# A change to a kernel

A Trainium2 kernel in raw Bass. Each change is traced through the code before it is run; then its result is given, and at the end why.

## The inputs

From the reference program:

~~~python
kernel_name = 'mk_flamingo_gated_d4_seqx_r8_6b1b33'
~~~

The reference program's inputs, by name, type and shape:

~~~text
x: float32 [4, 256, 256]
ctx_2048: float32 [4, 512, 256]
mask_BxS2_ik0: int32 [4, 512]
mask_BxS2_bk0: bool [4, 512]
g_xattn: float32 [4]
g_ffn: float32 [4]
L0_xattn_Wq: float32 [256, 256]
L0_xattn_bq: float32 [256]
L0_xattn_Wk: float32 [256, 256]
L0_xattn_bk: float32 [256]
L0_xattn_Wv: float32 [256, 256]
L0_xattn_bv: float32 [256]
L0_xattn_Wo: float32 [256, 256]
L0_xattn_bo: float32 [256]
L0_xattn_ln_gamma: float32 [256]
L0_xattn_ln_beta: float32 [256]
L0_xattn_residual_scale: float32 []
L0_ffn_gate_w: float32 [8, 256]
L0_ffn_w_gate: float32 [8, 256, 176]
L0_ffn_w_up: float32 [8, 256, 176]
L0_ffn_w_down: float32 [8, 176, 256]
L0_ffn_shgate_w: float32 [256]
L0_ffn_shw_gate: float32 [256, 352]
L0_ffn_shw_up: float32 [256, 352]
L0_ffn_shw_down: float32 [352, 256]
L1_ffn_router_w: float32 [256, 8]
L1_ffn_shared_gate: float32 [256, 256]
L1_ffn_shared_up: float32 [256, 256]
L1_ffn_shared_down: float32 [256, 256]
L1_ffn_w_gate: float32 [8, 256, 128]
L1_ffn_w_up: float32 [8, 256, 128]
L1_ffn_w_down: float32 [8, 128, 256]
L2_xattn_wq: float32 [256, 256]
L2_xattn_bq: float32 [256]
L2_xattn_wkv: float32 [512, 256]
L2_xattn_bkv: float32 [512]
L2_xattn_wp: float32 [256, 256]
L2_xattn_bp: float32 [256]
L2_ffn_up_weight: float32 [1024, 256]
L2_ffn_down_weight: float32 [256, 1024]
L2_ffn_up_scale: float32 [1024]
L2_ffn_down_scale: float32 [256]
L2_ffn_output_scale: float32 [1]
L3_xattn_context_lens: int32 [1]
L3_xattn_Wq: float32 [256, 256]
L3_xattn_bq: float32 [256]
L3_xattn_gq: float32 [256]
L3_xattn_Wk: float32 [256, 256]
L3_xattn_bk: float32 [256]
L3_xattn_gk: float32 [256]
L3_xattn_Wv: float32 [256, 256]
L3_xattn_bv: float32 [256]
L3_xattn_Wk_img: float32 [256, 256]
L3_xattn_bk_img: float32 [256]
L3_xattn_gk_img: float32 [256]
L3_xattn_Wv_img: float32 [256, 256]
L3_xattn_bv_img: float32 [256]
L3_xattn_Wo: float32 [256, 256]
L3_xattn_bo: float32 [256]
L3_ffn_gate_w: float32 [16, 256]
L3_ffn_w1: float32 [16, 352, 256]
L3_ffn_w2: float32 [16, 256, 176]
L3_ffn_shared_w1: float32 [704, 256]
L3_ffn_shared_w2: float32 [256, 352]
~~~

## The kernel

This version passes the check below. Parts that the changes do not touch are left out, as marked.

~~~python
from contextlib import ExitStack
import numpy as np
import concourse.bass as bass
from concourse import mybir
F32 = mybir.dt.float32
F32R = mybir.dt.float32r
I32 = mybir.dt.int32
U8 = mybir.dt.uint8
ACT = mybir.ActivationFunctionType
ALU = mybir.AluOpType
AX = mybir.AxisListType
P = 128
D = 256
KC = D // P
B = 4
S = 256
M = 512
T = B * S // P
QT = S // P
KT = M // P
NH = 16
HD = D // NH
NP = NH // 2
G = NH // 4
VW = HD + 1
IMG = 257
HALF = 512
# ... lines 28 to 34 left out
FFN = [dict(E=8, K=2, H=176, HS=352), dict(E=8, K=2, H=128, HS=256), None,
       dict(E=16, K=6, H=176, HS=352)]
# ... lines 37 to 43 stand in the diff
BIAS = {(0, WV): 0, (0, WO): 1, (2, WV): 2, (3, WV): 3, (3, WO): 4,
        (3, WQ): 5, (3, WK): 6, (3, WKI): 7, (3, WVI): 8}
NB = 5
R3_Q, R3_K, R3_KI, R3_MIX = range(4)
ACC_DONE = {2: 2 * T, 3: 3 * T}
FIRST_BUFFER = {0: 1, 2: 0, 3: 1}
# ... lines 50 to 56 stand in the diff
        3: ("ot", "oe", "wo", "wd")}
HOOKS = [{0: [("late", "ot"), ("late", "oe")], 1: [("late", "wo")], 2: [("late", "wd"), ("late", "wr")],
# ... lines 59 to 99 left out
RING_A = {0: (5,), 2: (2, 3, 5), 3: (2, 3)}
RING_B = {0: (3, 6, 7), 2: (6, 7), 3: (5, 6, 7)}
# ... lines 102 to 161 left out
    def at(pos, *step):
        if step in led:
            pos = -20000 + led.index(step)
        put.append((pos, len(put), step))
# ... lines 166 to 186 left out
        for part in range(PARTS):
# ... lines 188 to 214 left out
FILLS_A = ("dt", "wo")
# ... lines 216 to 219 left out
def emptied(blk, fill):
    name, b = (fill + (0,))[0:2]
    rest = fill[2:]
    if name == "ft":
        return "f_lo", b + 1
# ... lines 225 to 231 stand in the diff
        return "lo_done", ("ke", b) + rest
    if name == "tk":
# ... lines 234 to 251 left out
class Plan:
    def __init__(self, blk):
        self.blk, self.steps = blk, order(blk)
# ... lines 255 to 259 left out
        for kind, names in raised.items():
# ... lines 261 to 269 left out
        first = [st for some in led.values() for st in some]
        assert first == self.steps[:len(first)], blk
        self.steps = self.steps[len(first):len(self.steps) - len(self.late)]
        self.bank, self.before, self.left = {}, {}, {}
# ... lines 274 to 276 left out
        for st in first:
            if st[0] in FILLS_A + FILLS_B:
                ring = SECOND_SUMS if st in early else FIRST_SUMS
                bank = self.bank[st] = ring[turn.get(ring, 0) % 2]
                turn[ring] = turn.get(ring, 0) + 1
# ... lines 282 to 288 stand in the diff
        for st in self.steps + self.late:
            if st[0] in FILLS_A + ("mx",) + FILLS_B + FILLS_F:
                ring = RING_A[blk] if st[0] in FILLS_A + ("mx",) else RING_B[blk]
                if st in self.late:
                    ring = LATE_BANKS
# ... lines 294 to 302 left out
        last = {}
        for st in [st for some in self.lead.values() for st in some] + self.steps + self.late:
# ... lines 305 to 309 left out
def flamingo(nc, a, out):
    first = -(-nc.sbuf_base // 64) * 64
    top = [0]
    def at(name, offset, shape, dt=F32):
        return nc.alloc_sbuf_tensor_at(name, shape, dt, offset=first + offset)
# ... lines 315 to 339 left out
    PREG = region(24576)
    probs = at("probs", PREG, [P, 3, 2, 4, S])
# ... lines 342 to 347 stand in the diff
    w_hi = sb("w_hi", [P, 6, KC, D], F32R)
    WL = region(12288)
    w_lo = at("w_lo", WL, [P, 6, KC, D], F32R)
    w_raw = at("w_raw", WL, [P, 6, KC, D])
    w2_nat = at("w2_nat", WL + 4 * 2048, [P, 2, KC, D])
    w2_spread = at("w2_spread", WL, [P, 2, D])
    SREG = region(12288)
# ... lines 355 to 364 left out
    gate_raw = sb("gate_raw", [P, KC, 16])
    gate_hi = sb("gate_hi", [P, KC, 16], F32R)
    OREG = region(8192)
    o_t = at("o_t", OREG, [P, G, 2 * S])
# ... lines 369 to 375 stand in the diff
        ff_tensors.append({
            "xn": at(f"ff_xn{i}", SREG, [P, 4, D]),
            "xh": [at(f"ff_xh{i}{h}", k + 4096 * (h + 1), [P, KC, HALF], F32R) for h in range(2)],
            "xl": [at(f"ff_xl{i}", k + 12288, [P, KC, HALF], F32R), xl_second],
# ... lines 380 to 420 left out
    psum_cm = nc.psum_tensor("psum", [P, 8, 512], F32)
    ctx = ExitStack()
    psum = ctx.enter_context(psum_cm)
    sems = {}
# ... lines 425 to 427 left out
        return sems[name]
# ... lines 429 to 434 stand in the diff
        peak = blk != 0
        if kind in plans[blk].total:
# ... lines 437 to 442 left out
        if (kind, blk) not in counted:
            counted[kind, blk] = sum(attention_events(kind, g) for g in (0, 2, 3) if g < blk)
        return counted[kind, blk]
    ATTENTION_EVENTS = (
# ... lines 447 to 459 stand in the diff
    CHAINS = ["dve", "pool"]
# ... lines 461 to 471 left out
    def then(ins, kind):
        ins.then_inc(sems[kind], 1)
    def passes(eng, dst, lhs, rhs, start=True, stop=True, groups=KC):
        pairs = [(i, j) for i in range(len(lhs)) for j in range(len(rhs)) if i + j < 2]
        n = 0
        for k in range(groups):
            for i, j in pairs:
                last = eng.matmul(dst, lhs[i](k), rhs[j](k), start=start and n == 0,
                                  stop=stop and n == groups * len(pairs) - 1, skip_group_check=True)
                n += 1
        return last
# ... lines 483 to 491 left out
    def attention(blk):
# ... lines 493 to 495 left out
        plan = plans[blk]
        steps = plan.steps
# ... lines 498 to 501 left out
        def w(eng, kind, n):
            if kind[:2] == "f_":
                ff_wait(eng, blk, kind, n)
            elif n > 0:
                eng.wait_ge(sems[kind], n + before_attention("pw" if kind[:2] == "pw" else kind, blk))
# ... lines 507 to 510 left out
        class Run:
# ... lines 512 to 524 left out
            def late(self, name, i=None):
                some = [st for st in plan.late if st[0] == name]
                for st in some if i is None else some[i:i + 1]:
                    self.do(st)
        def wait_bank(eng, st):
            if st in plan.before:
                kind, n = plan.before[st]
                if kind[:2] == "f_" and st in led:
                    ff_wait(eng, blk - 1, kind, n)
# ... lines 534 to 542 left out
        def parts(mat, cols=slice(0, D)):
            p = [lambda c: w_hi[:, mat, c, cols], lambda c: w_lo[:, mat, c, cols]]
            return p[:1] if blk == 2 and mat in (WQ, WO) else p
        def add_bias(eng, dst, mat, m=P, stop=True):
# ... lines 547 to 562 left out
        def pe(eng):
# ... lines 564 to 760 left out
            def begin():
                if blk:
                    wait(eng, "f_acc", ACC_DONE[blk])
            return Run(do, begin)
        def act(eng, between={}):
# ... lines 766 to 768 left out
            def keys_hi(st):
                _, b, i = st
                if b and i == 0:
                    eng.wait_ge(sems["d_kw"], written(b - 1))
                if blk and b == 0 and i == 0:
                    ff_wait(eng, blk - 1, *(("f_xt", 2 * KC) if two else ("f_ct", 2)))
# ... lines 775 to 782 left out
            def queries_hi(st):
                b = st[1]
# ... lines 785 to 791 stand in the diff
                fill = ("q", b)
# ... lines 793 to 800 left out
            def squares(st):
                _, b, i = st
# ... lines 803 to 809 left out
            def values_of(st):
                _, b, i = st
# ... lines 812 to 815 left out
                def put(slot, kts, scale=1.0):
                    src = bank(fill)[:, kts[0] * D:(kts[-1] + 1) * D].rearrange("p (s h c) -> p s h c", c=HD, h=NH)
# ... lines 818 to 826 left out
            def maxima_turned(st):
                _, b, ph = st
# ... lines 829 to 834 left out
            def exponentials(c, u):
# ... lines 836 to 847 left out
                src = psum[:, score_banks[n % len(score_banks)], :]
# ... lines 849 to 861 left out
            def do(st):
# ... lines 863 to 880 left out
                elif st[0] == "fe":
                    w(eng, "st_full", UNITS_OF_BATCH * (B - 1))
                    ff_parts[blk].turned_hi(eng, 0, st[1], plan.bank["ft", st[1]])
# ... lines 884 to 890 stand in the diff
                if two:
                    for v_buf in range(2):
                        eng.activation(values[:, v_buf, 2, 0:NH * VW].rearrange("p (h c) -> p h c", c=VW)[:, :, HD],
                                       is_img[:, 2:3].to_broadcast([P, NH]), ACT.Copy)
            return Run(do, begin)
        def pool_root(eng, n, src, dst, width, times=None):
# ... lines 897 to 902 left out
        def pool(eng, between={}):
            def move(dst, src, name):
                eng.dma_start(dst, src).then_inc(sems[name], 16)
# ... lines 906 to 908 left out
            def constant_rows(b):
                for m in range(2):
                    r, n = 64 * m + AUG, HD - 1 if two else HD
                    src = a["aug_k"][layer, 0:n].rearrange("r (one c) -> r one c", one=1)
                    move(kst[buf(b)][r:r + n, :, :], src.to_broadcast([n, NP, M]), f"d_au{buf(b)}")
                    if two:
                        src = kept.rearrange("(r one) c -> r (one c)", r=1).rearrange("r (one c) -> r one c", one=1)
                        move(kst[buf(b)][r + n:r + HD, :, :], src.to_broadcast([1, NP, M]), f"d_au{buf(b)}")
            def keys_in(b, ph):
# ... lines 918 to 920 left out
                for m in range(2):
                    src = kd[b, m, :, :, pairs, :].rearrange("s r j c -> (s r) j c")
                    move(kst[buf(b)][64 * m:64 * m + AUG, pairs, :], src, f"d_r{buf(b)}{ph}")
            def queries_in(b, ph):
# ... lines 925 to 930 left out
                for m in range(2):
                    src = qd[b, m, 0:slots, :, pairs, :].rearrange("s r j c -> (s r) j c")
# ... lines 933 to 970 left out
            def begin():
                if blk:
                    wait(eng, "f_acc", ACC_DONE[blk])
                    zero_stack(eng, qst[buf(1)])
            return Run(do, begin)
        def dve(eng, between={}):
# ... lines 977 to 999 left out
            def ln(st):
# ... lines 1001 to 1006 stand in the diff
                for qt in range(QT):
# ... lines 1008 to 1022 left out
            def mean_square(st):
                _, b, i = st
# ... lines 1025 to 1028 left out
            def normal(st):
                _, b, i = st
                fill = ("q", b) if i == 2 else ("kp", b, i)
                if blk == 2 and b == 0:
                    eng.wait_ge(sems["d_rows2"], 32)
                if two:
                    w(eng, "pw_out", root_of[("ms", b, i)])
                    if b == 0:
                        eng.wait_ge(sems["d_rows3a"], 48)
                        if i:
                            eng.wait_ge(sems["d_rows3"], 32)
# ... lines 1040 to 1058 left out
            def keys_lo(st):
                _, b, i = st
# ... lines 1061 to 1064 left out
                else:
                    cols = slice(2 * P * i, 2 * P * (i + 1))
# ... lines 1067 to 1117 left out
            def divide(st):
# ... lines 1119 to 1132 left out
                spread = inv.rearrange("p (h one) -> p h one", one=1).to_broadcast([P, NH, HD])
# ... lines 1134 to 1143 left out
            def finish(st):
# ... lines 1145 to 1156 left out
                for qt in range(QT):
                    src = bank(fill)[:, qt * S:(qt + 1) * S]
# ... lines 1159 to 1166 left out
                if blk == 0:
                    eng.wait_ge(sems["d_rows0"], 32)
# ... lines 1169 to 1201 left out
            def do(st):
# ... lines 1203 to 1211 left out
                elif st[0] == "fe":
                    if st[1] == 0:
                        w(eng, "st_full", UNITS_OF_BATCH * (B - 1))
                    if st[1] == 0 and blk != 2:
                        eng.wait_ge(sems["d_qw"], written(B - 1))
                        ff_parts[blk].clear(eng)
# ... lines 1218 to 1225 stand in the diff
                    normal(st)
                elif st[0] in ("ke", "te"):
# ... lines 1228 to 1249 left out
        def sp(eng, first_weights, between={}):
            def move(dst, src, name):
                eng.dma_start(dst, src).then_inc(sems[name], 16)
# ... lines 1253 to 1280 left out
    def counts(f, kind):
        n = 2 * TILES[f]
        if kind in ("f_gf", "f_hm", "f_hh", "f_hr", "f_dd", "f_w1h", "f_w2h"):
            return n
        if kind in ("f_xt", "f_hi", "f_lo"):
            return 2 * KC
        if kind in ("f_xn", "f_acc"):
            return T
        if kind in ("f_pin", "f_pout"):
            return 2
        if kind in ("f_d0", "f_d1"):
# ... lines 1292 to 1305 stand in the diff
        def __init__(self, f):
            self.f, self.sign = f, f == 2
            self.E, self.K = (0, 0) if self.sign else (FFN[f]["E"], FFN[f]["K"])
# ... lines 1309 to 1311 left out
        def w(self, eng, kind, n):
            ff_wait(eng, self.f, kind, n)
        def root(self, eng, h):
            self.w(eng, "f_pin", h + 1)
            then(eng.tensor_tensor(rstd[:, 4:8], ve[:, 4:8], half_neg[:, 4:8], ALU.pow), "f_pout")
# ... lines 1317 to 1323 left out
            then(eng.tensor_scalar(ve[:, 4:8], mv[:, 4:8, 1], LN_EPS, None, ALU.add), "f_pin")
# ... lines 1325 to 1339 left out
        def turned_hi(self, eng, h, c, bank):
            self.w(eng, "f_xt", KC * h + c + 1)
            then(eng.activation(self.tensors["xh"][h][:, c, :], psum[:, bank, :], ACT.Copy), "f_hi")
            if h == 0 and c == 1 and not self.sign:
                eng.wait_ge(sems["d_gate"], 16 * (ROUTED.index(self.f) + 1))
# ... lines 1345 to 1347 left out
            then(eng.tensor_tensor(self.tensors["xl"][h][:, c, :], psum[:, bank, :],
                                   self.tensors["xh"][h][:, c, :].bitcast(F32), ALU.subtract), "f_lo")
# ... lines 1350 to 1353 left out
        def logits(self, eng, h, bank):
            xh, xl, n = self.tensors["xh"][h], self.tensors["xl"][h], self.EL
            self.w(eng, "f_lo", KC * (h + 1))
            self.w(eng, "f_gl", 1)
            for t in range(4):
                cols = slice(t * P, (t + 1) * P)
                last = passes(eng, psum[:, bank, t * n:(t + 1) * n],
                              [lambda c: xh[:, c, cols], lambda c: xl[:, c, cols]],
                              [lambda c: gate_hi[:, c, 0:n], lambda c: gate_lo[:, c, 0:n]])
            then(last, "f_rt")
# ... lines 1364 to 1370 stand in the diff
        def exponentials(self, eng, h, bank):
            ts = slice(4 * h, 4 * h + 4)
            self.w(eng, "f_re", h + 1)
# ... lines 1374 to 1376 left out
        def route(self, eng, h, part, bank):
            E, K = self.E, self.K
            ts = slice(4 * h, 4 * h + 4)
            def dl(ins):
                link(eng, "dve", ins)
            def spread(i):
# ... lines 1383 to 1390 stand in the diff
            elif part == 1:
                self.w(eng, "f_ree", h + 1)
                dl(eng.tensor_reduce(rt_s[:, 1, ts], p_, AX.X, ALU.add))
# ... lines 1394 to 1413 left out
        def turn_weights(self, eng, h, bank):
            EC = self.EC
            self.w(eng, "f_cb", h + 1)
# ... lines 1417 to 1430 stand in the diff
        blocks = a[f"ff{f}"]
        sign = f == 2
        tiles = TILES[f]
        N = 2 * tiles
        ff = part.tensors
        ff_s, ff_h, ff_hh, ff_hl = ff["s"], ff["h"], ff["hh"], ff["hl"]
# ... lines 1437 to 1441 left out
        at = {n: list(names) for n, names in HOOKS[f].items()}
        for n, some in LEADS.get(f + 1, {}).items():
            assert n <= N - 2 and (n >= tiles + 2 or all(st[0] != "ln" for st in some))
            at.setdefault(n, []).append(("lead", n))
        B1, B2 = 2, 3
        def steps(step, first, last, hooks=None):
            n = first
            if hooks:
                while n <= min(max(hooks), last):
                    step(n, n % 2, n, n // 2)
                    hooks.get(n, lambda: None)()
                    n += 1
            pairs = (last - n + 1) // 2
            n0 = n
            if pairs > 1:
                with step.eng.Fori(0, pairs) as i:
                    step(i * 2 + n0, n0 % 2, n0, i + n0 // 2)
                    step(i * 2 + (n0 + 1), (n0 + 1) % 2, n0, i + (n0 + 1) // 2)
                n += 2 * pairs
            while n <= last:
                step(n, n % 2, n, n // 2)
                n += 1
# ... lines 1464 to 1467 left out
        def half_of(some):
            return some // tiles
# ... lines 1470 to 1480 left out
        def program(eng, body, does):
            hooks = hooked(eng, does)
            step = Step(eng, body)
# ... lines 1484 to 1489 left out
        def pe(eng, heads=None, lead=None):
            def gate(n, slot, h):
                w(eng, "f_w1h" if sign else "f_w1r", n + 1)
                w(eng, "f_hm" if sign else "f_sd", n - 1)
                lhs = [wcols(ff_wh, BG, slot)] + ([] if sign else [wcols(ff_wl, BG, slot)])
# ... lines 1495 to 1508 stand in the diff
                c0 = SD if sign else BD
                rhs = [lambda c: ff_wh[:, slot, c0:c0 + D]]
                if not sign:
                    rhs.append(lambda c: ff_wl[:, slot, 2 * D:3 * D])
                for t in range(4):
                    cols = slice(t * P, (t + 1) * P)
# ... lines 1515 to 1517 left out
            def bank_left(eng, bank):
                if f != 1:
                    kind, n = plans[f].left[bank]
                    if kind[:2] == "f_":
                        w(eng, kind, n)
                    else:
                        eng.wait_ge(sems[kind], n + before_attention(kind, f))
# ... lines 1525 to 1530 left out
            w(eng, "f_lo", KC)
# ... lines 1532 to 1555 stand in the diff
                    for bank in SECOND_SUMS:
                        kind, count = plan.lead_left[bank]
                        eng.wait_ge(sems[kind], count + before_attention(kind, f + 1))
# ... lines 1559 to 1565 stand in the diff
        def loaded(eng, slot, j):
            eng.wait_ge(sems[f"d_fu{slot}"], (j + (ff_before(f, f"f_d{slot}") + 1)) * 16)
        def loaded_down(eng, slot, j):
            eng.wait_ge(sems[f"d_fd{slot}"], (j + (ff_before(f, f"f_d{slot}") + 1)) * 16)
        def act(eng, heads=None, lead=None):
# ... lines 1571 to 1576 left out
            def split_up(n, slot, j):
                loaded(eng, slot, j)
                if sign:
                    w(eng, "f_hm", n - 1)
                    w(eng, "f_gf", n - 1)
# ... lines 1582 to 1588 stand in the diff
                loaded_down(eng, slot, j)
                w(eng, "f_dd", n - 1)
                c0 = SD if sign else BD
                then(eng.activation(ff_wh[:, slot, c0:c0 + D], raw(n, slot)[:, c0:c0 + D],
                                    ACT.Sign if sign else ACT.Copy), "f_w2h")
            def silu(n, slot):
                w(eng, "f_gf", n + 1)
                w(eng, "f_hm", n - 1)
# ... lines 1597 to 1603 stand in the diff
            split_down(0, 0, 0)
# ... lines 1605 to 1607 left out
            if not sign:
                silu(0, 0)
                silu(1, 1)
            hooks.get(0, lambda: None)()
            split_up(2, 0, 1)
# ... lines 1613 to 1624 stand in the diff
        def pool(eng, heads=None, lead=None, extra=None):
            def lo_up(n, slot):
                w(eng, "f_w1h", n + 1)
                then(eng.tensor_tensor(ff_wl[:, slot, 0:2 * D], raw(n, slot)[:, 0:2 * D],
                                       ff_wh[:, slot, 0:2 * D].bitcast(F32), ALU.subtract), "f_w1r")
            def lo_down(n, slot):
# ... lines 1631 to 1636 stand in the diff
            if sign:
# ... lines 1638 to 1641 left out
            lo_up(0, 0)
# ... lines 1643 to 1668 stand in the diff
                w(eng, "f_hr", n - 1)
                then(eng.tensor_scalar(ff_h[:, slot, :], psum[:, GATE_BANKS[slot], :], fscale[:, slot:slot + 1], 0.0,
                                       ALU.mult, ALU.max), "f_hm")
            def half_lo(n, slot):
                w(eng, "f_hh", n + 1)
                then(eng.tensor_tensor(ff_hl[:, slot, :], ff_h[:, slot, :], ff_hh[:, slot, :].bitcast(F32),
                                       ALU.subtract), "f_hr")
            def add(e, h):
                w(e, "f_dd", tiles * (h + 1))
                if sign:
                    e.wait_ge(sems["d_down"], 16)
                for t in range(4 * h, 4 * h + 4):
# ... lines 1681 to 1684 left out
                    else:
                        ins = e.scalar_tensor_tensor(xt_, acc(t), g_all[:, 4 + f:5 + f], xt_, ALU.mult, ALU.add)
                    then(ins, "f_acc")
            does = {"clear": lambda e: part.clear(e),
# ... lines 1689 to 1695 stand in the diff
            hooks.get(0, lambda: None)()
            if sign:
                relu(0, 0)
                relu(1, 1)
# ... lines 1700 to 1709 stand in the diff
                if sign:
# ... lines 1711 to 1717 stand in the diff
            w(eng, "f_acc", T)
        pieces = ((0, SD), (SD, SW)) if sign else ((0, BD), (BD, BW))
        def load_tile(eng, n, tile, slot):
            for name, free, (c0, c1) in zip("ud", ("f_w1h", "f_w2h") if sign else ("f_w1r", "f_w2r"), pieces):
                if not isinstance(n, int) or n > 3:
                    w(eng, free, n - 1)
                elif n > 1:
                    if f != 1:
                        attention_over(eng, f, "o_full")
                    eng.wait_ge(sems[f"d_f{name}{slot}"], 16 * (ff_before(f, f"f_d{slot}") + 1))
                eng.dma_start(raw(n, slot)[:, c0:c1], blocks[bass.ds(tile, 1), :, c0:c1].rearrange(
                    "one p c -> p (one c)")).then_inc(sems[f"d_f{name}{slot}"], 16)
# ... lines 1730 to 1742 stand in the diff
            wait(eng, "c_lo", b)
            for c in range(KC):
# ... lines 1745 to 1777 left out
        def ahead(name):
            if name == "diag":
                ff_wait(eng, 0, "f_acc", 4)
# ... lines 1781 to 1797 left out
        def main():
            eng.wait_ge(sems["f_acc"], T)
# ... lines 1800 to 1864 left out
    def memory_dve(eng):
# ... lines 1866 to 1892 left out
        def ahead(name):
            if name == "scale":
                eng.wait_ge(sems["d_w2n"], 16)
# ... lines 1896 to 1925 left out
            elif name == "mask":
                eng.wait_ge(sems["d_mask1"], 16)
# ... lines 1928 to 1984 left out
    ff = [feed_forward(f) for f in range(4)]
    block = ctx.enter_context(nc.Block())
    @block.sync
    def _(eng):
        def load(dst, src, name):
            eng.dma_start(dst, src).then_inc(sems[name], 16)
# ... lines 1991 to 2018 left out
        def rows_of_queries():
            for b in range(B):
                src = a["aug_q"].rearrange("r (one c) -> r one c", one=1)
# ... lines 2022 to 2025 left out
        heads(0, ff[0][5], {("qw", 0): rest, ("qw", 1): more, ("qw", 3): rows_of_queries}).main()
# ... lines 2027 to 2032 stand in the diff
        for i, m in enumerate((WK, WV)):
            load(w_raw[:, m], a["w2"][:, m - 1], "d_w2")
            ff[0][4](eng, 8 + i, 8 + i)
# ... lines 2036 to 2047 left out
        eng.wait_ge(sems["f_acc"], T)
        ff[1][5](eng, 0)
        ff[1][5](eng, 2)
        ff_wait(eng, 0, "f_gl", 1)
        load(gate_raw[:, :, :], a["gate1"], "d_gate")
        eng.wait_ge(sems["d_rows3a"], 32)
# ... lines 2054 to 2059 stand in the diff
        ff[1][4](eng, 14, 2 * TILES[1] - 1)
        heads2.send("qw")
# ... lines 2062 to 2076 left out
        heads3 = heads(3, ff[3][5])
        heads3.send("kw")
        heads3.send("qw")
# ... lines 2080 to 2085 stand in the diff
            eng.wait_ge(sems["f_acc"], 3 * T + t + 1)
            load(out_rows[t], x[:, t, :], "d_out")
        eng.wait_ge(sems["d_out"], 16 * T)
    @block.gpsimd
    def _(eng):
# ... lines 2091 to 2093 left out
        def start():
            eng.wait_ge(sems["xn_done"], 1)
            then(eng.memset(bias_raw[:, :, :], 0.0), "z_done")
            for dst, src in ((mask_i[:, :], a["mask_keys"]), (lens_i[:, :], a["lens"].to_broadcast([P, 1])),
# ... lines 2098 to 2100 left out
                eng.dma_start(dst, src).then_inc(sems["d_small"], 16)
            link(eng, "pool", eng.memset(values[:, :, :, :], 0.0))
            for buf in range(2):
                one = values[:, buf, 0:4, 0:NH * VW].rearrange("p s (h c) -> p s h c", c=VW)[:, :, :, HD]
                eng.memset(one, 1.0)
            eng.wait_ge(sems["d_ident"], 48)
# ... lines 2107 to 2116 left out
        def weights2(i):
            eng.wait_ge(sems["d_w2"], 32)
# ... lines 2119 to 2135 left out
    def _(eng):
# ... lines 2137 to 2142 left out
        def values_matrix():
            context(1)
            w_part(WV)
            eng.wait_ge(sems["d_bias"], 80)
            then(eng.activation(bias[:, :, :], bias_raw[:, :, :], ACT.Copy), "bias_h")
            eng.wait_ge(sems["v_init"], 1)
        def others():
            context(2)
            context(3)
            eng.wait_ge(sems["d_small"], 16 * 5)
# ... lines 2153 to 2158 left out
        eng.wait_ge(sems["d_ident"], 48)
# ... lines 2160 to 2171 left out
    def _(eng):
# ... lines 2173 to 2179 left out
        eng.wait_ge(sems["d_ident"], 48)
# ... lines 2181 to 2188 left out
        def context(b):
            eng.wait_ge(sems["ct_h"], b + 1)
            cols = slice(b * M, (b + 1) * M)
# ... lines 2192 to 2207 left out
        def masks():
            eng.wait_ge(sems["d_small"], 16 * 5)
# ... lines 2210 to 2214 left out
            eng.wait_ge(sems["d_bias"], 80)
# ... lines 2216 to 2235 left out
    def _(eng):
# ... lines 2237 to 2248 left out
def kernel(**inputs):
# ... lines 2250 to 2254 left out
    def tiles_of(f, gate, up, down):
        n, spec = TILES[f], FFN[f]
        out = np.zeros((n, P, BW), np.float32)
# ... lines 2258 to 2273 stand in the diff
    turned = np.array([(2 * j + m) * HD + r for m in range(2) for r in range(HD) for j in range(NP)])
    arrays = {}
    arrays["x"] = v["x"].reshape(B * S, D)
# ... lines 2277 to 2312 left out
        arrays[name] = v[name]
    for name in ("L2_xattn_bq", "L3_xattn_gq", "L3_xattn_gk", "L3_xattn_gk_img"):
        arrays[name] = v[name][turned]
    gate0 = np.concatenate([v["L0_ffn_gate_w"].T, v["L0_ffn_shgate_w"][:, None]], 1)
    for f, m in ((0, gate0), (1, v["L1_ffn_router_w"]), (3, v["L3_ffn_gate_w"].T)):
        arrays[f"gate{f}"] = chunks(np.pad(m, ((0, 0), (0, 16 - m.shape[1]))))
    arrays["ff0"] = tiles_of(
        0, np.concatenate([units(v["L0_ffn_w_gate"]), v["L0_ffn_shw_gate"]], 1),
# ... lines 2321 to 2329 stand in the diff
        3, np.concatenate([units(w1[:, :, 0:H3]), sw1[:, 0:HS3]], 1),
        np.concatenate([units(w1[:, :, H3:]), sw1[:, HS3:]], 1),
        np.concatenate([v["L3_ffn_w2"].transpose(0, 2, 1).reshape(-1, D), v["L3_ffn_shared_w2"].T], 0))
# ... lines 2333 to 2347 left out
~~~

## The check

Each version is built for the chip and then run in the instruction-level simulator with its race detector on. The run must end, and the outputs must be finite and agree with the reference within bounds. A version can fail by a data race, a semaphore race, a deadlock, NaN or inf, wrong values, a read of memory that it has not written, or a refusal by the build. The simulator fills memory that was never written with NaN and refuses most reads of bytes that still belong to an earlier tile. The race detector takes semaphore waits and drains, with what follows from them, as order. Queue order serves between TensorE's matmuls and transposes, except in the row-tile case below; on another engine it does not order a compute instruction's write after an earlier compute instruction's read, whatever the distance. It also counts as data races, when nothing orders them, two engines on one PSUM bank and 32-partition quadrant, reads included; two matmuls from different row tiles of one tiling mode into one bank and quadrant; and two Pool instructions in which different Q7 cores both read or both write the same 16 partitions, the cores being counted from each operand's start partition. A wait on an engine's compute instruction covers its earlier compute instructions. Most reads of SBUF or PSUM bytes last written under another tensor's name are refused, padding included.

## Change 1, to the kernel above

~~~diff
--- before.py
+++ after.py
@@ -37,7 +37,10 @@
 UNITS = [f["E"] * f["H"] + f["HS"] if f else 1024 for f in FFN]
 TILES = [-(-u // P) for u in UNITS]
 ROUTED = [0, 1, 3]
-BG, BU, BS, BD, BW = 0, D, 2 * D, 2 * D + P, 3 * D + P
+SHARED_FIRST = {0: False, 1: True, 3: False}
+BG, BU, BD, BW = 0, D, 2 * D, 3 * D
+RUN = 16
+RUNS = P // RUN
 SU, SS, SD, SW = 0, D, D + 1, 2 * D + 1
 WQ, WK, WV, WO, WKI, WVI = range(6)
 MATS = {0: 4, 2: 2, 3: 6}
@@ -50,7 +53,7 @@
 FF_REGION = {0: 1, 1: 1, 2: 0, 3: 1}
 def hooks(first, *lists):
     return {first + i: list(names) for i, names in enumerate(lists)}
-GATE_BANKS, UP_BANK, SPREAD_BANK = (5, 6), 7, 4
+GATE_BANKS, UP_BANKS = (5, 6), (7, 4)
 LATE_BANKS = (2, 3)
 FIRST_SUMS, SECOND_SUMS = (0, 1), (2, 3)
 LATE = {0: ("ot", "oe", "wo", "wd", "wr", "wn"), 2: ("ot", "oe", "wo", "wd", "wn"),
@@ -225,7 +228,7 @@
     if name == "lg":
         return "f_ree", 1
     if name == "ct":
-        return "f_ctd", 1
+        return "f_cth", 1
     if name == "xt":
         return "lo_done", ("xe", b)
     if name == "kt":
@@ -282,7 +285,7 @@
                 if bank in self.lead_left:
                     self.before[st] = self.lead_left[bank]
                 else:
-                    self.before[st] = ("f_acc", 4) if ring == FIRST_SUMS else ("f_lo", 2 * KC) if blk == 3 else ("f_ctd", 2)
+                    self.before[st] = ("f_acc", 4) if ring == FIRST_SUMS else ("f_lo", 2 * KC) if blk == 3 else ("f_cth", 2)
                 kind, by = emptied(blk, st)
                 self.lead_left[bank] = kind, self.count[kind, by]
         turn = {}
@@ -342,6 +345,7 @@
     ff_raw = at("ff_raw", PREG, [P, 2, BW])
     ff_wh = at("ff_wh", PREG + 2 * BW * 4, [P, 2, BW], F32R)
     ff_wl = at("ff_wl", PREG + 4 * BW * 4, [P, 2, 3 * D], F32R)
+    ff_w = at("ff_w", PREG + 6 * BW * 4, [P, 2, HALF])
     pn = at("pn", KREG + 24576, [P, 2, M])
     pt_lo = at("pt_lo", KREG + 8192, [P, 2, KT, P], F32R)
     bias_raw = at("bias_raw", PREG + 16384, [P, NB, D])
@@ -369,7 +373,7 @@
     pt_hi = at("pt_hi", OREG, [P, 2, KT, P], F32R)
     xl_second = at("ff_xl_second", OREG, [P, KC, HALF], F32R)
     down_row = at("down_row", OREG + 4096, [P, D])
-    combine = [at(f"combine{i}", (SREG + 8192, OREG + 4096)[i], [P, HALF], F32R) for i in range(2)]
+    combine = [at(f"combine{i}", (SREG + 8192, OREG + 4096)[i], [P, HALF]) for i in range(2)]
     ff_tensors = []
     for i in range(2):
         k, q = KREG + 16384 * i, QREG + 16384 * i
@@ -429,6 +433,8 @@
     kd = nc.dram_tensor("keys_out", (B, 2, 3, HD, NP, M), F32, kind="Internal").ap()
     qd = nc.dram_tensor("queries_out", (B, 2, 4, HD, NP, S), F32, kind="Internal").ap()
     nd = nc.dram_tensor("maxima_out", (B, HALVES, 64, P), F32, kind="Internal").ap()
+    wm = {f: [nc.dram_tensor(f"weights_out{f}{h}", (TILES[f], RUNS, HALF), F32, kind="Internal").ap() for h in range(2)]
+          for f in ROUTED}
     kept = nc.dram_tensor("kept", (KT, P), F32, kind="Internal").ap()
     plans = {blk: Plan(blk) for blk in (0, 2, 3)}
     def attention_events(kind, blk):
@@ -447,13 +453,13 @@
         "xn_done a_full b_full hi_done lo_done ss_done kn_done v_done nm_done dt_done wo_done "
         "st_full p_exp p_done mx_full mx_done o_full o_done neg_done on_done pw_in pw_out").split()
     FF_EVENTS = (
-        "f_xn f_xt f_hi f_lo f_rt f_cb f_ct f_cth f_ctd f_pin f_pout f_gf f_sd f_uf f_td f_cf f_hm f_hh "
+        "f_xn f_xt f_hi f_lo f_rt f_cb f_ct f_cth f_pin f_pout f_gf f_sd f_sw f_uf f_hm f_hh "
         "f_hr f_dd f_w1h f_w1r f_w2h f_w2r f_acc f_gh f_gl f_re f_ree").split()
     MEMORY_EVENTS = ("c_xn c_xt c_hi c_lo c_cnh c_cnl c_sf c_mx c_pn c_tf c_th c_tl c_pv c_x c_pin c_pout "
                      "c_mr q_int q_t q_tc q_diag q_sp q_sc").split()
     LOADS = ([f"d_x{b}" for b in range(B)] + [f"d_ct{b}" for b in range(B)] + [f"d_w0{m}" for m in range(4)] +
              [f"d_w3{m}" for m in range(6)] +
-             ("d_small d_ident d_bias d_w2 d_w2n d_rows0 d_rows2 d_rows3 d_rows3a d_gate d_mask1 d_down d_fu0 d_fu1 d_fd0 d_fd1 "
+             ("d_small d_ident d_bias d_w2 d_w2n d_rows0 d_rows2 d_rows3 d_rows3a d_gate d_mask1 d_down d_fu0 d_fu1 d_fd0 d_fd1 d_fw0 d_fw1 d_wm "
               "d_cn0 d_cn1 d_out d_kw d_qw d_nw d_r00 d_r01 d_r10 d_r11 d_nr0 d_nr1 d_kept d_aq d_au0 d_au1").split())
     START = ("v_init ct_l0 ones_done beta_used bp_used z_done g_tanh ct_h ct_l w0_h w0_l bias_h bias_l w2_l "
              "w3_l aug_done q_zeroed s_zeroed").split()
@@ -785,7 +791,7 @@
                 if b:
                     eng.wait_ge(sems["d_qw"], written(b - 1))
                 elif blk == 2:
-                    ff_wait(eng, 1, "f_cf", TILES[1])
+                    eng.wait_ge(sems["d_wm"], weights_written(1, 0))
                 if blk:
                     copy_hi(st, ("tq", b), qt_st[:, :, 0, :], bank(("tq", b)).rearrange("p (m c) -> p m c", m=2))
                     return
@@ -884,7 +890,7 @@
                 elif st[0] == "ro" and st[1] == 0:
                     ff_parts[blk].exponentials(eng, 0, plan.bank["lg",])
                 elif st[0] == "ce":
-                    ff_parts[blk].weights_hi(eng, 0, plan.bank["ct",])
+                    ff_parts[blk].weights(eng, 0, plan.bank["ct",])
                 if st in between:
                     between[st]()
             def begin():
@@ -1001,6 +1007,8 @@
                 b = st[1]
                 if blk == 0 and b:
                     eng.wait_ge(sems[f"d_x{b}"], 16)
+                if blk:
+                    ff_wait(eng, blk - 1, "f_acc", QT * (b + 1))
                 for qt in range(QT):
                     last = eng.bn_stats(stat[:, qt, :], x[:, QT * b + qt, :])
                 dl(last)
@@ -1218,8 +1226,6 @@
                     ff_parts[blk].turned_lo(eng, 0, st[1], plan.bank["ft", st[1]])
                 elif st[0] == "ro":
                     ff_parts[blk].route(eng, 0, st[1], plan.bank["lg",])
-                elif st[0] == "ce":
-                    ff_parts[blk].weights_lo(eng, 0, plan.bank["ct",])
                 elif st[0] == "ms":
                     mean_square(st)
                 elif st[0] == "kk":
@@ -1292,14 +1298,18 @@
             return TILES[f]
         if f == 2:
             return 0
-        return {"f_sd": n, "f_uf": n, "f_td": n, "f_cf": n, "f_w1r": n, "f_w2r": n, "f_rt": 2, "f_re": 2,
-                "f_ree": 2, "f_cb": 2, "f_ct": 2, "f_cth": 2, "f_ctd": 2, "f_gh": 1, "f_gl": 1}[kind]
+        if kind in ("d_fw0", "d_fw1"):
+            return TILES[f]
+        return {"f_sd": n, "f_uf": n, "f_sw": n, "f_w1r": n, "f_w2r": n, "f_rt": 2, "f_re": 2,
+                "f_ree": 2, "f_cb": 2, "f_ct": 2, "f_cth": 2, "f_gh": 1, "f_gl": 1}[kind]
     def ff_before(f, kind):
         return sum(counts(g, kind) for g in range(f))
     def ff_wait(eng, f, kind, n):
         if isinstance(n, int) and ff_before(f, kind) + n <= 0:
             return
         eng.wait_ge(sems[kind], n + ff_before(f, kind))
+    def weights_written(f, h):
+        return 16 * 2 * (2 * ROUTED.index(f) + h + 1)
     def attention_over(eng, blk, kind):
         eng.wait_ge(sems[kind], before_attention(kind, blk) + attention_events(kind, blk))
     class Part:
@@ -1364,7 +1374,6 @@
         def got(self, bank):
             return psum[:, bank, 0:4 * self.EL].rearrange("p (t e) -> p t e", e=self.EL)
         def clear(self, eng):
-            eng.memset(combine[0][:, :].bitcast(F32), 0.0)
             eng.memset(rt_w[:, :, self.E:24], -1.0)
             if self.f:
                 eng.memset(rt_c[:, :, self.E:self.E + 1], 1.0)
@@ -1383,8 +1392,6 @@
                 return rt_s[:, i, ts].rearrange("p (t one) -> p t one", one=1).to_broadcast([P, 4, E])
             p_ = rt_w[:, ts, 0:E]
             if part == 0:
-                if h:
-                    eng.memset(combine[1][:, :].bitcast(F32), 0.0)
                 self.w(eng, "f_rt", h + 1)
                 dl(eng.tensor_reduce(rt_s[:, 0, ts], self.got(bank)[:, :, 0:E], AX.X, ALU.max))
                 then(eng.tensor_tensor(p_, self.got(bank)[:, :, 0:E], spread(0), ALU.subtract), "f_re")
@@ -1417,14 +1424,9 @@
             for t in range(4):
                 last = eng.transpose(psum[0:EC, bank, t * P:(t + 1) * P], rt_c[:, 4 * h + t, 0:EC], ident)
             then(last, "f_ct")
-        def weights_hi(self, eng, h, bank):
+        def weights(self, eng, h, bank):
             self.w(eng, "f_ct", h + 1)
             then(eng.activation(combine[h][0:self.EC, :], psum[0:self.EC, bank, :], ACT.Copy), "f_cth")
-        def weights_lo(self, eng, h, bank):
-            EC = self.EC
-            self.w(eng, "f_cth", h + 1)
-            then(eng.tensor_tensor(combine[h][32:32 + EC, :], psum[0:EC, bank, :], combine[h][0:EC, :].bitcast(F32),
-                                   ALU.subtract), "f_ctd")
     ff_parts = [Part(f) for f in range(4)]
     def feed_forward(f):
         part = ff_parts[f]
@@ -1495,14 +1497,10 @@
                 xh, xl = ff["xh"][h], ff["xl"][h]
                 then(passes(eng, psum[:, GATE_BANKS[slot], :], lhs, [lambda c: xh[:, c, :], lambda c: xl[:, c, :]]), "f_gf")
             def up(n, slot, h):
-                w(eng, "f_td", n)
+                w(eng, "f_hm", n - 1)
                 lhs = [wcols(ff_wh, BU, slot), wcols(ff_wl, BU, slot)]
                 xh, xl = ff["xh"][h], ff["xl"][h]
-                then(passes(eng, psum[:, UP_BANK, :], lhs, [lambda c: xh[:, c, :], lambda c: xl[:, c, :]]), "f_uf")
-            def spread(n, slot, h):
-                w(eng, "f_hm", n)
-                then(eng.matmul(psum[:, SPREAD_BANK, :], ff_wh[:, slot, BS:BS + P], combine[h][:, :], start=True, stop=True),
-                     "f_cf")
+                then(passes(eng, psum[:, UP_BANKS[slot], :], lhs, [lambda c: xh[:, c, :], lambda c: xl[:, c, :]]), "f_uf")
             def down(n, slot, h, first=False):
                 w(eng, "f_w2h" if sign else "f_w2r", n + 1)
                 w(eng, "f_hr", n + 1)
@@ -1532,24 +1530,20 @@
             bank_left(eng, GATE_BANKS[0])
             gate(0, 0, 0)
             if not sign:
-                bank_left(eng, UP_BANK)
+                bank_left(eng, UP_BANKS[0])
                 up(0, 0, 0)
             bank_left(eng, GATE_BANKS[1])
             gate(1, 1, 0)
             hooks.get(0, lambda: None)()
             if not sign:
-                w(eng, "f_ctd", 1)
                 if f != 1:
                     attention_over(eng, f, "o_done")
-                spread(0, 0, 0)
                 up(1, 1, 0)
-                spread(1, 1, 0)
             hooks.get(1, lambda: None)()
             def body(n, slot, some, _):
                 h = half_of(some)
                 if some == tiles and isinstance(n, int) and n == tiles:
                     w(eng, "f_lo", 2 * KC)
-                    w(eng, "f_ctd", 2 if not sign else 0)
                 gate(n, slot, h)
                 if isinstance(n, int) and n == tiles + 2 and f + 1 in LEADS:
                     plan = plans[f + 1]
@@ -1559,7 +1553,6 @@
                 down(n - 2, slot, half_of(some - 2), first=isinstance(n, int) and n in (2, tiles + 2))
                 if not sign:
                     up(n, slot, h)
-                    spread(n, slot, h)
             program(eng, body, does)
             for n in (N - 2, N - 1):
                 down(n, n % 2, 1)
@@ -1582,7 +1575,7 @@
                     eng.activation(fscale[:, slot:slot + 1], raw(n, slot)[:, SS:SS + 1], ACT.Copy)
                     ins = eng.activation(ff_wh[:, slot, SU:SU + D], raw(n, slot)[:, SU:SU + D], ACT.Sign)
                 else:
-                    w(eng, "f_cf", n - 1)
+                    w(eng, "f_uf", n - 1)
                     ins = eng.activation(ff_wh[:, slot, 0:BD], raw(n, slot)[:, 0:BD], ACT.Copy)
                 then(ins, "f_w1h")
             def split_down(n, slot, j):
@@ -1597,7 +1590,7 @@
                 then(eng.activation(ff_s[:, slot, :], psum[:, GATE_BANKS[slot], :], ACT.Silu), "f_sd")
             does = {"halves": lambda e, h: [part.turned_hi(e, h, c, B1 + c) for c in range(KC)],
                     "route": lambda e, h, p: part.exponentials(e, h, B1) if p == 0 else None,
-                    "combine": lambda e, h: part.weights_hi(e, h, B2),
+                    "combine": lambda e, h: part.weights(e, h, B2),
                     "late": lambda e, *name: heads.late(*name), "lead": lambda e, n: lead.lead(n), "mem": lambda e, name: lead(name)}
             hooks = hooked(eng, does)
             split_up(0, 0, 0)
@@ -1613,12 +1606,12 @@
             half_hi(0, 0)
             hooks.get(1, lambda: None)()
             def body(n, slot, some, j):
-                if not sign:
-                    silu(n, slot)
                 last = isinstance(n, int) and n == N - 1
                 if not last:
                     split_up(n + 1, 1 - slot, j + slot)
                 half_hi(n - 1, 1 - slot)
+                if not sign:
+                    silu(n, slot)
                 split_down(n, slot, j)
             program(eng, body, does)
             half_hi(N - 1, (N - 1) % 2)
@@ -1631,6 +1624,10 @@
                 w(eng, "f_w2h", n + 1)
                 then(eng.tensor_tensor(ff_wl[:, slot, 2 * D:3 * D], raw(n, slot)[:, BD:BD + D],
                                        ff_wh[:, slot, BD:BD + D].bitcast(F32), ALU.subtract), "f_w2r")
+            def weighted(n, slot, j):
+                eng.wait_ge(sems[f"d_fw{slot}"], (j + (ff_before(f, f"d_fw{slot}") + 1)) * 16)
+                w(eng, "f_sd", n + 1)
+                then(eng.tensor_tensor(ff_s[:, slot, :], ff_s[:, slot, :], ff_w[:, slot, :], ALU.mult), "f_sw")
             does = {"statistics": lambda e, h: part.root(e, h), "extra": lambda e, i: extra(i),
                     "late": lambda e, *name: heads.late(*name), "lead": lambda e, n: lead.lead(n), "mem": lambda e, name: lead(name)}
             hooks = hooked(eng, does)
@@ -1643,26 +1640,25 @@
             lo_down(0, 0)
             lo_up(1, 1)
             lo_down(1, 1)
+            weighted(0, 0, 0)
             hooks.get(0, lambda: None)()
             lo_up(2, 0)
+            weighted(1, 1, 0)
             hooks.get(1, lambda: None)()
-            def body(n, slot, some, _):
+            def body(n, slot, some, j):
                 if not (isinstance(n, int) and n == N - 1):
                     lo_up(n + 1, 1 - slot)
+                weighted(n, slot, j)
                 lo_down(n, slot)
             program(eng, body, does)
         def dve(eng, heads=None, lead=None):
             def dl(ins):
                 link(eng, "dve", ins)
             def gated(n, slot):
-                w(eng, "f_sd", n + 1)
+                w(eng, "f_sw", n + 1)
                 w(eng, "f_uf", n + 1)
-                then(eng.tensor_tensor(ff_s[:, slot, :], ff_s[:, slot, :], psum[:, UP_BANK, :], ALU.mult), "f_td")
-            def weighted(n, slot):
-                w(eng, "f_cf", n + 1)
-                w(eng, "f_td", n + 1)
                 w(eng, "f_hh", n - 1)
-                then(eng.tensor_tensor(ff_h[:, slot, :], ff_s[:, slot, :], psum[:, SPREAD_BANK, :], ALU.mult), "f_hm")
+                then(eng.tensor_tensor(ff_h[:, slot, :], ff_s[:, slot, :], psum[:, UP_BANKS[slot], :], ALU.mult), "f_hm")
             def relu(n, slot):
                 w(eng, "f_gf", n + 1)
                 w(eng, "f_w1h", n + 1)
@@ -1689,7 +1685,7 @@
                     "statistics": lambda e, h: part.statistics(e, h), "normal": lambda e, h: part.normalize(e, h),
                     "halves": lambda e, h: [part.turned_lo(e, h, c, B1 + c) for c in range(KC)],
                     "route": lambda e, h, p: part.route(e, h, p, B1),
-                    "combine": lambda e, h: part.weights_lo(e, h, B2), "add": add,
+                    "add": add,
                     "late": lambda e, *name: heads.late(*name), "lead": lambda e, n: lead.lead(n), "mem": lambda e, name: lead(name)}
             hooks = hooked(eng, does)
             hooks.get(-1, lambda: None)()
@@ -1700,10 +1696,8 @@
                 half_lo(0, 0)
             else:
                 gated(0, 0)
-                weighted(0, 0)
+                half_lo(0, 0)
                 gated(1, 1)
-                half_lo(0, 0)
-                weighted(1, 1)
             hooks.get(1, lambda: None)()
             def body(n, slot, some, _):
                 half_lo(n - 1, 1 - slot)
@@ -1711,7 +1705,6 @@
                     relu(n, slot)
                 else:
                     gated(n, slot)
-                    weighted(n, slot)
             program(eng, body, does)
             half_lo(N - 1, (N - 1) % 2)
             add(eng, 1)
@@ -1730,13 +1723,60 @@
         def sp_first(eng, first):
             for n in range(first, first + 2):
                 load_tile(eng, n, n, n % 2)
+        def weights_out(eng, h):
+            spec, ends = FFN[f], RUNS * tiles
+            runs = wm[f][h].rearrange("t g c -> (t g) c")
+            e0, each = spec["HS"] // RUN if SHARED_FIRST[f] else 0, spec["H"] // RUN
+            e1 = e0 + spec["E"] * each
+            w(eng, "f_cth", h + 1)
+            src = combine[h][0:spec["E"], :].rearrange("e (one c) -> e one c", one=1)
+            eng.dma_start(runs[e0:e1, :].rearrange("(e g) c -> e g c", g=each),
+                          src.to_broadcast([spec["E"], each, HALF])).then_inc(sems["d_wm"], 16)
+            s0, s1 = (0, e0) if e0 else (e1, ends)
+            src = combine[h][spec["E"]:spec["E"] + 1, :].rearrange("e (one c) -> e one c", one=1)
+            eng.dma_start(runs[s0:s1, :].rearrange("(one g) c -> one g c", one=1),
+                          src.to_broadcast([1, s1 - s0, HALF])).then_inc(sems["d_wm"], 16)
+        def load_weights(eng, n, tile, slot, h):
+            w(eng, "f_sw", n - 1)
+            if isinstance(n, int) and SHARED_FIRST[f] and n % tiles < FFN[f]["HS"] // P:
+                eng.dma_start(ff_w[:, slot, :], a["one"].to_broadcast([P, HALF])).then_inc(sems[f"d_fw{slot}"], 16)
+                return
+            src = wm[f][h][bass.ds(tile, 1), :, :].rearrange("one g (r c) -> (one g) r c", r=1)
+            eng.dma_start(ff_w[:, slot, :], src.to_broadcast([RUNS, RUN, HALF])).then_inc(sems[f"d_fw{slot}"], 16)
+        def sp_weights(eng):
+            if f != 1:
+                attention_over(eng, f, "o_full")
+            ones = 2 if SHARED_FIRST[f] else 0
+            for n in range(ones):
+                load_weights(eng, n, n, n % 2, 0)
+            weights_out(eng, 0)
+            eng.wait_ge(sems["d_wm"], weights_written(f, 0))
+            for n in range(ones, 4):
+                load_weights(eng, n, n, n % 2, 0)
         def sp(eng, first, last):
             def load(n, slot, some, _):
-                load_tile(eng, n, n - tiles * half_of(some), slot)
+                h = half_of(some)
+                load_tile(eng, n, n - tiles * h, slot)
+                if not sign:
+                    load_weights(eng, n, n - tiles * h, slot, h)
             step = Step(eng, load)
             steps(step, first, min(last, tiles - 1))
-            steps(step, max(first, tiles), last)
-        return pe, act, pool, dve, sp, sp_first
+            first = max(first, tiles)
+            if first == tiles <= last and not sign:
+                ones = 2 if SHARED_FIRST[f] else 0
+                for n in range(tiles, tiles + ones):
+                    load_tile(eng, n, n - tiles, n % 2)
+                    load_weights(eng, n, n - tiles, n % 2, 1)
+                n = tiles + ones
+                load_tile(eng, n, ones, n % 2)
+                weights_out(eng, 1)
+                load_tile(eng, n + 1, ones + 1, (n + 1) % 2)
+                eng.wait_ge(sems["d_wm"], weights_written(f, 1))
+                for m in (n, n + 1):
+                    load_weights(eng, m, m - tiles, m % 2, 1)
+                first = n + 2
+            steps(step, first, last)
+        return pe, act, pool, dve, sp, sp_first, sp_weights
     def memory_pe(eng):
         def turn_x(b):
             wait(eng, "c_xn", b + 1)
@@ -2027,6 +2067,7 @@
         eng.wait_ge(sems["aug_done"], 1)
         load(kept, keep_rows, "d_kept")
         load(w2_nat[:, :, :, :], a["w2_nat"], "d_w2n")
+        ff[0][6](eng)
         ff[0][4](eng, 4, 7)
         attention_over(eng, 0, "wo_done")
         cn_rows = a["ctx"].rearrange("(b t p) n -> b p t n", p=P, t=KT)
@@ -2054,6 +2095,7 @@
         load(rows[0:1, R3_MIX, :], a["L3_xattn_gk_img"].rearrange("(one n) -> one n", one=1), "d_rows3a")
         for m in (WKI, WVI):
             load(w_raw[:, m], a["w3"][:, m], f"d_w3{m}")
+        ff[1][6](eng)
         ff[1][4](eng, 4, 13)
         heads2 = heads(2, ff[2][5])
         heads2.send("kw")
@@ -2080,6 +2122,7 @@
         ff_wait(eng, 1, "f_gl", 1)
         load(gate_raw[:, :, :], a["gate3"], "d_gate")
         heads3.main()
+        ff[3][6](eng)
         ff[3][4](eng, 4, 2 * TILES[3] - 1)
         out_rows = out.rearrange("(t p) n -> t p n", p=P)
         for t in range(T):
@@ -2258,16 +2301,11 @@
         pad = n * P - UNITS[f]
         gate, up = (np.pad(m, ((0, 0), (0, pad))) for m in (gate, up))
         down = np.pad(down, ((0, pad), (0, 0)))
-        owner = np.concatenate([np.repeat(np.arange(spec["E"]), spec["H"]), np.full(spec["HS"], spec["E"]),
-                                np.full(pad, -1)])
         for t in range(n):
             cols = slice(t * P, (t + 1) * P)
             out[t, :, BG:BG + D] = chunks(gate[:, cols]).reshape(P, D)
             out[t, :, BU:BU + D] = chunks(up[:, cols]).reshape(P, D)
             out[t, :, BD:BD + D] = down[cols]
-            select = (owner[None, cols] == np.arange(32)[:, None]).astype(np.float32)
-            out[t, 0:32, BS:BS + P] = select
-            out[t, 32:64, BS:BS + P] = select
         return out
     def units(m):
         return m.transpose(1, 0, 2).reshape(D, -1)
@@ -2321,9 +2359,10 @@
         np.concatenate([units(v["L0_ffn_w_up"]), v["L0_ffn_shw_up"]], 1),
         np.concatenate([v["L0_ffn_w_down"].reshape(-1, D), v["L0_ffn_shw_down"]], 0))
     arrays["ff1"] = tiles_of(
-        1, np.concatenate([units(v["L1_ffn_w_gate"]), v["L1_ffn_shared_gate"]], 1),
-        np.concatenate([units(v["L1_ffn_w_up"]), v["L1_ffn_shared_up"]], 1),
-        np.concatenate([v["L1_ffn_w_down"].reshape(-1, D), v["L1_ffn_shared_down"]], 0))
+        1, np.concatenate([v["L1_ffn_shared_gate"], units(v["L1_ffn_w_gate"])], 1),
+        np.concatenate([v["L1_ffn_shared_up"], units(v["L1_ffn_w_up"])], 1),
+        np.concatenate([v["L1_ffn_shared_down"], v["L1_ffn_w_down"].reshape(-1, D)], 0))
+    arrays["one"] = np.ones((1, HALF), np.float32)
     H3, HS3 = FFN[3]["H"], FFN[3]["HS"]
     w1, sw1 = v["L3_ffn_w1"].transpose(0, 2, 1), v["L3_ffn_shared_w1"].T
     arrays["ff3"] = tiles_of(
~~~

### Trace

1. The hunks, in order.
- Constants: the select columns leave the tile, BD = 512 and BW = 768; `RUN` = 16, `RUNS` = 8; `UP_BANKS` = (7, 4).
- `emptied` and the lead's `before`: `f_ctd` becomes `f_cth`.
- `ff_w` at PREG + 6·BW·4; `combine` becomes F32.
- DRAM `wm[f][h]`; semaphores `f_sw`, `d_fw0`, `d_fw1`, `d_wm` added, `f_ctd`, `f_td`, `f_cf` removed.
- `queries_hi` waits `d_wm`; `ce` is one ACT step; `ln` gains an `f_acc` wait.
- `counts`, `weights_written`; both combine memsets and `weights_lo` go.
- PE loses `spread`; `up` alternates banks. ACT runs `silu` after `half_hi`. Pool gains `weighted`. DVE keeps one `gated`.
- SP gains `weights_out`, `load_weights`, `sp_weights`, and a split at the half boundary.
- Host: no select matrix; layer 1 puts shared units first; array `one`.

2. Space in PREG (24576 bytes): raw 0 to 6144, wh to 12288, wl to 18432, and `ff_w`, 2·512·4 = 4096, to 22528. It fits. `bias_raw` spans 16384 to 21504 and `probs` covers everything. Can a DMA enter while `probs` is read? `sp_weights` begins with `attention_over(eng, f, "o_full")` for f 0 and 3, the guard that tiles 2 and 3 already use. For f = 1 the load waits `f_sw` instead. In the other direction, block 2 and block 3 wait `f_acc`, which follows `f_dd`, `f_hr`, `f_hm` and `f_sw`. Ordered.

3. Row arithmetic. f = 0: 14 tiles, 112 runs, experts 8·11 = 88, shared and padding 88 to 112. f = 1: 10 tiles, 80 runs, shared 0 to 16, experts 16 to 80 with 8 each. f = 3: 25 tiles, 200 runs, experts 0 to 176, rest to 200. Every run is written. Padding units carry zero weights. In layer 1 shared units are 256 = tiles 0 and 1, exactly the ones that `n % tiles < FFN[f]["HS"] // P` feeds with `one`; `rt_c[:, :, E]` is also set to 1.0 for f = 1. The three host matrices are permuted alike. Values agree: (silu·w)·up.

4. Is the load legal? Its target is `ff_w[:, slot, :]`, 128 × 512, and its source is 8 × 16 × 512 with a zero middle step. Row order is 16g + r, so data matches; the element counts match. The two shapes differ in rank, and no printed line shows whether the builder takes that; this remains a residual risk, not a finding. A source may repeat elements by the Trainium skill's DMA page, and each destination element is named once. The two stores write disjoint run ranges.

5. `d_wm`: each `weights_out` issues 2·16, and `weights_written` gives 32, 64, 96, 128, 160, 192. SP waits for the full sum before the next pair is issued, so no partial counts from two pairs mix. ACT's wait in `queries_hi` is 96, after the read of layer 1's `combine[0]`. Correct for the SREG overlap.

6. `d_fw`: load n waits `f_sw` n − 1, so weighted(n − 2) is over. Pool waits (j + before + 1)·16 with j = n // 2. Layer 0: n = 0 waits 16, n = 2 waits 32, n = 27 waits 224. Layer 1 starts at before = 14, so n = 0 waits 240, and its load waits `f_sw` 28 − 1 = 27, the count of n = 26 on slot 0. A second DMA never flies on the same semaphore. Closed by `w(eng, "f_sw", n - 1)`.

7. Does SP block sooner? load_tile(n) already waits `f_w2r` n − 1, which Pool raises in `lo_down(n - 2)`, after `weighted(n - 2)` in the body. So the new `f_sw` wait adds no cycle for n ≥ 4. In the prologue weighted(0) needs silu(0) and the first load; for f = 0 and 3 the attention block's own `ce` step supplies `f_cth` 1, and layer 1 uses ones, since its `combine` may only come at hook 0. Closed.

8. The boundary. In layer 0, SP issues tile 14, then `weights_out(1)` waits `f_cth` 2. PE formerly demanded `f_ctd` 2 before gate(14), so the ACT combine hook lies no later than iteration 13, which needs split_up(14), whose tile is issued. Layer 1: tiles 10, 11, 12 go out first. The calls (4, 13) and (14, 19) fit: the block handles 10 to 13, then `first` = 14. For layer 0 a call ending exactly at 14 would load 15 twice; those calls are left out. Layer 3's single call fits.

9. Steady loop, n = 6. PE: gate(6) waits `f_w1r` 7 and `f_sd` 5; down(4) waits `f_hr` 5; up(6) waits `f_hm` 5. ACT: split_up(7) waits `f_uf` 6, half_hi(5) follows `f_hm` 6, then silu(6). Pool: lo_up(7), weighted(6) after `f_sd` 7. DVE: half_lo(5), gated(6) after `f_sw` 7 and `f_uf` 7. Each points to an earlier action; no cycle. At n = 27 split_up and lo_up are skipped and the tails match. Prologue: weighted(1) follows lo_up(2), which needs split_up(2), which needs only `f_uf` 1 and tile 2. No cycle.

10. Removed DVE wait: gated(n) overwrites `ff_h[slot]`, which half_lo(n − 2) read on DVE, and queue order does not serve. Is `f_hr` n − 1 known? `relu` states it, `gated` does not. But `f_uf` n + 1 comes from up(n), behind down(n − 2), which waited `w(eng, "f_hr", n + 1)` for its own n, so n − 1. Ordered. ACT's reader is covered by `f_hh`.

11. `ff_s`: silu writes after `f_hm` n − 1, later than Pool's in-place product. `ff_wh` is rewritten after `f_uf` n − 1, and gate(n − 2) precedes up(n − 2) on TensorE; Pool's reads were awaited by gate. Pool's operands are SBUF, and gated has one PSUM input.

12. Banks. up(n) reuses 7 or 4 after `f_hm` n − 1. Bank 4 first enters at up(1), after the retained `o_done` wait; in layer 1 `f_hm` at before + 0 covers layer 0's last reader, gated(27), and the memory attention's later readers were awaited through `c_pn`. Banks 2 and 3: PE lost `f_ctd` 2. For layer 1, tile 10 uses ones, so does down(10) know ACT has left bank 3? It waits `f_hr`, from half_lo(10), from half_hi(10), behind ACT's combine hook in its queue. A wait covers earlier ones on that engine.

13. `combine` without memset: only rows 0 to E are read, written by ACT. Its order after SREG's `d_qw` passes through `clear`, the route, `f_cb` and `f_ct`.

14. `ln` waits T·(blk − 1) + 2(b + 1): block 2 asks 10 for b = 0 and 12 for b = 1, given by add(0); b = 2 and 3 need add(1), and no printed lead places them earlier.

15. No fault is found in the printed lines. The riskiest new access is the DMA into `ff_w`, closed by `f_sw` n − 1 one way and `d_fw` the other. Residual doubt lies in the mixed-rank DMA, the plan tables and layer 0's left-out load calls. A pass is the likelier outcome.

Verdict before the run: it passes the check (chance of passing: 72 in 100).

### Result

The version passed the check. It also gave the right result on a Trainium2 chip.

## Why change 1 passed

A near version failed with a data race:

~~~text
RaceCondition: Single-core race (core 0)
READ(x_49) without proper synchronization with prior op WRITE(x_49) which is DVE instruction #550, but this READ is only synchronized with DVE instructions through #549.
Prior Instruction I-5498 : DVE TensorScalarPtr wait:S[f_dd]>=38 out=[dt.float32@x_49_set:[[2048, 128], [1, 256]]] in=[dt.float32@psum_set:[[4096, 128], [1, 256]], dt.float32@g_all_133_set+5:[[8, 128], [1, 1]], dt.float32@x_49_set:[[2048, 128], [1, 256]]] op0=AluOpType.mult reverse0=False op1=AluOpType.add reverse1=False apply_transpose=False is_tensor_scalar_addr=False is_scalar_tensor_tensor=True is_tensor_tensor_scan=False negate_second_output=False  update:S[f_acc]++1
[cut]
~~~

From that version to this one (the hunks that bear on the fault; 5 others are left out):

~~~diff
--- before.py
+++ after.py
@@ -1008,4 +1008,6 @@
                 if blk == 0 and b:
                     eng.wait_ge(sems[f"d_x{b}"], 16)
+                if blk:
+                    ff_wait(eng, blk - 1, "f_acc", QT * (b + 1))
                 for qt in range(QT):
                     last = eng.bn_stats(stat[:, qt, :], x[:, QT * b + qt, :])
~~~

The likeliest break was the lead's `ln` for block 2, which runs on DVE inside layer 1 and reads `x` soon after `add` rewrote it. The line that keeps it right is `ff_wait(eng, blk - 1, "f_acc", QT * (b + 1))`.

In the near version the message names the write: `S[f_dd]>=38` is 28 counts of layer 0 plus 10 tiles of layer 1, and `g_all` at +5 is `4 + f` with f = 1. So DVE #550 is layer 1's `add` of half 0, at tile 0. The reader is cut from the message; likely it is the `bn_stats` of block 2's batch 0. It was ordered only through #549, the instruction before that write. With the line, batch 0 waits for `f_acc` 8 + 2 = 10, so tiles 0 and 1 are written.

The kernel before the change had no such line. There `weighted` held `w(eng, "f_td", n + 1)`, a DVE wait on DVE's own preceding `gated`, and a wait covers earlier instructions; that likely ordered `add` too. The change removed it. The waits left in iteration n, `f_sw`, `f_uf` and `f_hh`, reach DVE no further than `f_hm` n, which is gated(n − 1) (step 9 has half_hi(5) after `f_hm` 6); an `add` hooked after iteration n − 1 comes behind that, so it is not covered.

The rule comes from the stated check and the message: DVE queue order does not make a read after a write ordered. The Trainium skill's VectorE page says the same of a DRAIN.

The trace in hindsight. No step decided the case fully: step 10 examined the removed DVE wait for `ff_h` only, and step 14 tested whether the new `f_acc` wait could block, with correct values 10 and 12, but not why it is needed. The link between the lost `f_td` wait and `x` was missed, so step 15 ranked `ff_w` riskiest.

Step 4's open doubt about the mixed-rank DMA is settled: it built and gave right values. Step 8's doubt about layer 0's left-out load calls is settled by the pass as well. Steps 8, 12 and 14 rested partly on left-out hook and lead tables.

To carry over. When a change removes a wait that an engine makes on its own earlier instruction, list every later read on that engine which the wait also ordered, including work hooked in from another stage, such as a DVE read of data a preceding DVE `add` rewrote.
